# A change to a kernel

A Trainium2 kernel in raw Bass. Each change is traced through the code before it is run; then its result is given, and at the end why.

## The inputs

From the reference program:

~~~python
kernel_name = 'mk_perceiver_d1_seqx_r8_2c7224'
~~~

The reference program's inputs, by name, type and shape:

~~~text
x: float32 [64, 64, 128]
ctx_1024: float32 [64, 128, 128]
mask_Bx1x1xS2_ik0: int32 [64, 1, 1, 128]
L0_xattn_Wq: float32 [128, 128]
L0_xattn_bq: float32 [128]
L0_xattn_Wk: float32 [128, 128]
L0_xattn_bk: float32 [128]
L0_xattn_Wv: float32 [128, 128]
L0_xattn_bv: float32 [128]
L0_xattn_Wo: float32 [128, 128]
L0_xattn_bo: float32 [128]
L0_attn_Wq: float32 [128, 512]
L0_attn_Wk: float32 [128, 512]
L0_attn_Wv: float32 [128, 128]
L0_attn_Wg: float32 [128, 128]
L0_attn_Wgk1: float32 [128, 16]
L0_attn_Wgk2: float32 [16, 512]
L0_attn_bgk2: float32 [512]
L0_attn_Wo: float32 [128, 128]
L0_attn_gnw: float32 [32]
L0_ffn_router_w: float32 [128, 8]
L0_ffn_router_b: float32 [8]
L0_ffn_w1: float32 [8, 128, 1024]
L0_ffn_w2: float32 [8, 512, 128]
~~~

## The kernel

This version passes the check below. Parts that the changes do not touch are left out, as marked.

~~~python
from contextlib import ExitStack
import concourse.bass as bass
from concourse import mybir
F32 = mybir.dt.float32
BF16 = mybir.dt.bfloat16
I32 = mybir.dt.int32
ALU = mybir.AluOpType
ACT = mybir.ActivationFunctionType
AX = mybir.AxisListType
P = 128
B, SQ, D = 64, 64, 128
SK = 128
# ... lines 13 to 16 left out
NT = B * SQ // P
# ... lines 18 to 20 left out
def cross_attention(nc, rows, xres, ident, wts, slots, later, x, ctx_in, mask, Wq, bq, Wk, bk, Wv, bv, Wo, bo, ident_in, heads_in):
# ... lines 22 to 24 left out
    with ExitStack() as ctx:
        def sb(name, shape, dt=F32):
            return ctx.enter_context(nc.sbuf_tensor(name, shape, dt))
        def psum(name):
            return ctx.enter_context(nc.psum_tensor(name, [P, 512], F32))
# ... lines 30 to 52 left out
        on = sb("on", [P, 2, 64])
# ... lines 54 to 70 left out
        def run(eng, step, tail):
            for i in range(3):
                step(i, i % 2)
            with eng.Fori(3, NT - 3, 2) as i:
                step(i, 1)
                step(i + 1, 0)
            for i in range(NT - 3, NT):
                step(i, i % 2)
            tail(NT)
        def from_(i, k):
            return not isinstance(i, int) or i >= k
        def has(i, k):
            return not isinstance(i, int) or i + k < NT
# ... lines 84 to 104 left out
        def _(pool):
# ... lines 106 to 117 left out
            def power(i, p):
                pool.wait_ge(s["veps_ready"], i + 1)
                nc.gpsimd.tensor_tensor(rstd[:, p:p + 1], veps[:, p:p + 1], halfs[:, :], ALU.pow).then_inc(s["rstd_ready"], 1)
            def prepare(i, p):
# ... lines 122 to 126 left out
                nc.gpsimd.tensor_tensor(xres[:, bass.ds(i, 1), :], xres[:, bass.ds(i, 1), :],
                                        bor[:, :].rearrange("p (n d) -> p n d", n=1), ALU.add).then_inc(s["residual_ready"], 1)
# ... lines 129 to 155 left out
        def _(act):
# ... lines 157 to 172 left out
            def evacuate(i, u):
# ... lines 174 to 177 left out
                nc.scalar.activation(pts[:, u, :], PT[u % 2][:, :], ACT.Copy).then_inc(s["pt_out"], 1)
            def turned_out(i, p):
                act.wait_ge(s["turned"], i + 1)
                if from_(i, 2):
                    act.wait_ge(s["q_ready"], i - 1)
                nc.scalar.activation(xt[:, p, :], TB[:, 0:384], ACT.Copy).then_inc(s["turned_out"], 1)
# ... lines 184 to 188 left out
            def q_out(i, p):
                act.wait_ge(s["q_ready"], i + 1)
# ... lines 191 to 193 left out
            def ot_out(i):
                act.wait_ge(s["ot_ready"], i + 1)
                if from_(i, 1):
                    act.wait_ge(s["y_ready"], i)
                nc.scalar.activation(ot[:, :, :, :], KO[0:64, 256:512].rearrange("p (b t q) -> p t b q", b=2, t=2),
                                     ACT.Copy).then_inc(s["ot_out"], 1)
            def step(i, p):
# ... lines 201 to 205 left out
                if has(i, 1):
                    turned_out(i + 1, 1 - p)
                exp(i, 1)
                if has(i, 1):
# ... lines 210 to 212 left out
                if has(i, 1):
# ... lines 214 to 218 left out
            def tail(i):
                evacuate(i - 1, 2)
                ot_out(i - 2)
                evacuate(i - 1, 3)
                ot_out(i - 1)
            turned_out(0, 0)
            k_out(0, 0)
            q_out(0, 0)
            run(act, step, tail)
        @block.vector
        def _(dve):
# ... lines 230 to 245 left out
            def aggregate(i, p):
                nc.vector.bn_aggr(aggr[:, p, :], stats[:, p, :]).then_inc(s["aggr_ready"], 1)
                dve.wait_ge(s["aggr_ready"], i + 1)
                nc.vector.tensor_scalar(veps[:, p:p + 1], aggr[:, p, 1:2], EPS, None, ALU.add).then_inc(s["veps_ready"], 1)
            def scale(i, p):
                dve.wait_ge(s["rstd_ready"], i + 1)
                if from_(i, 2):
                    dve.wait_ge(s["turned"], i - 1)
                nc.vector.tensor_scalar(xn[:, p, :].rearrange("p (n d) -> p n d", n=1), xres[:, bass.ds(i, 1), :],
                                        aggr[:, p, 0:1], rstd[:, p:p + 1], ALU.subtract, ALU.mult).then_inc(s["xn_ready"], 1)
            def kv_out(i, p):
# ... lines 257 to 259 left out
                for b in range(2):
                    nc.vector.tensor_tensor(vx[:, p, b, :, 0:16],
                                            VY[:, P * b:P * b + P].rearrange("p (j w) -> p j w", j=8),
                                            bvr[:, :].rearrange("p (j w) -> p j w", j=8), ALU.add).then_inc(s["kv_out"], 1)
            def divide(i):
                dve.wait_ge(s["pv_ready"], NU * (i + 1))
                if from_(i, 1):
                    dve.wait_ge(s["ot_ready"], i)
                nc.vector.reciprocal(rc[:, :].rearrange("p (b j a) -> p b j a", b=2, j=8), o_ps[:, :, :, 16:17]).then_inc(s["rc_ready"], 1)
                dve.wait_ge(s["rc_ready"], i + 1)
                for t in range(2):
                    r = slice(64 * t, 64 * t + 64)
                    nc.vector.tensor_tensor(on[r, :, :].rearrange("p b (j d) -> p b j d", j=8), o_ps[r, :, :, 8 * t:8 * t + 8],
                                            rc[r, :].rearrange("p (b j a) -> p b j a", b=2, j=8).broadcast_to([64, 2, 8, 8]),
                                            ALU.mult).then_inc(s["on_ready"], 1)
            def add(i):
                dve.wait_ge(s["y_ready"], i + 1)
                dve.wait_ge(s["residual_ready"], i + 1)
                nc.vector.tensor_tensor(xres[:, bass.ds(i, 1), :], VY[:, 256:384].rearrange("p (n d) -> p n d", n=1),
                                        xres[:, bass.ds(i, 1), :], ALU.add).then_inc(s["x1_ready"], 1)
            def step(i, p):
                unit(i, 0)
                unit(i, 1)
                if from_(i, 2):
                    add(i - 2)
                if has(i, 2):
                    norm(i + 2, p)
                unit(i, 2)
                if has(i, 2):
# ... lines 289 to 291 left out
                if has(i, 1):
                    kv_out(i + 1, 1 - p)
                if has(i, 2):
                    scale(i + 2, p)
                unit(i, 3)
            def tail(i):
                add(i - 2)
                divide(i - 1)
                add(i - 1)
            dve.wait_ge(const_in, 16 * NCONST)
            dve.wait_ge(ones_set, 4)
            for i in range(2):
                norm(i, i)
                aggregate(i, i)
                scale(i, i)
            kv_out(0, 0)
            run(dve, step, tail)
        @block.tensor
        def _(pe):
# ... lines 311 to 328 left out
            def turn_prob(i, u):
# ... lines 330 to 333 left out
                for c in range(4):
                    last = nc.tensor.transpose(PT[u % 2][:, c * P:c * P + P], prob[:, u, c * P:c * P + P], ident[:, :])
                last.then_inc(s["pt_ready"], 1)
            def values(i, u, p):
# ... lines 338 to 341 left out
                if u == 0 and from_(i, 1):
                    pe.wait_ge(s["on_ready"], 2 * i)
# ... lines 344 to 348 left out
            def turn(i, p):
                pe.wait_ge(s["xn_ready"], i + 1)
                pe.wait_ge(tile_in[p], 48 * (half(i, p) + 1))
                if from_(i, 1):
                    pe.wait_ge(s["q_out"], i)
                for b in range(2):
                    nc.tensor.transpose(TB[:, b * P:b * P + P], cin[:, p, b, :], ident[:, :])
                nc.tensor.transpose(TB[:, 256:384], xn[:, p, :], ident[:, :]).then_inc(s["turned"], 1)
            def keys_values(i, p):
                pe.wait_ge(s["turned_out"], i + 1)
# ... lines 359 to 369 left out
            def queries(i, p):
                pe.wait_ge(s["turned_out"], i + 1)
                nc.tensor.matmul(TB[:, 384:512], wq[:, :], xt[:, p, 256:384], start=True, stop=True).then_inc(s["q_ready"], 1)
            def output_divided(i):
                pe.wait_ge(s["on_ready"], 2 * (i + 1))
                pe.wait_ge(s["k_out"], (i + 3) if has(i, 2) else NT)
            def turn_output(i):
                for b in range(2):
                    last = nc.tensor.transpose(KO[0:64, 256 + b * P:384 + b * P], on[:, b, :], ident[:, :])
                last.then_inc(s["ot_ready"], 1)
            def project(i):
                pe.wait_ge(s["ot_out"], i + 1)
                pe.wait_ge(s["kv_out"], 2 * (i + 3) if has(i, 2) else 2 * NT)
                for t in range(2):
                    last = nc.tensor.matmul(VY[:, 256:384], ot[:, t, :, :].rearrange("p b q -> p (b q)"), wo2[:, t, :],
                                            start=(t == 0), stop=(t == 1))
                last.then_inc(s["y_ready"], 1)
            def step(i, p):
# ... lines 388 to 395 left out
                if has(i, 1):
                    turn(i + 1, 1 - p)
                logits(i, 1, p)
                if has(i, 1):
                    queries(i + 1, 1 - p)
                if from_(i, 2):
                    project(i - 2)
# ... lines 403 to 405 left out
                if has(i, 1):
# ... lines 407 to 414 left out
            def tail(i):
# ... lines 416 to 421 left out
                project(i - 2)
# ... lines 423 to 425 left out
                project(i - 1)
            pe.wait_ge(const_in, 16 * NCONST)
            pe.wait_ge(ones_set, 4)
            turn(0, 0)
            keys_values(0, 0)
            queries(0, 0)
            run(pe, step, tail)
def linear_attention(nc, xres, ident, wts):
    HG, DK, DV, LR = 4, 128, 32, 16
    NB = B * SQ // 512
    T4 = 512 // P
    with ExitStack() as ctx:
        def sb(name, shape, dt=F32):
            return ctx.enter_context(nc.sbuf_tensor(name, shape, dt))
        def psum(name):
            return ctx.enter_context(nc.psum_tensor(name, [P, 512], F32))
        def sem(name):
            return ctx.enter_context(nc.semaphore(name))
        xt = sb("g_xt", [D, NB, 512])
        xs = sb("g_xs", [D, 512])
        low = sb("g_low", [LR + 1, NB, 512])
        val = sb("g_val", [P, NB, T4, P])
        silu = sb("g_silu", [P, NB, 512])
# ... lines 449 to 452 left out
        neg, mag = (sb("g_" + n, [P, 2, 512]) for n in ("neg", "mag"))
        cum, grow, decay = (sb("g_" + n, [P, 2, 512]) for n in ("cum", "grow", "decay"))
        qg, ki, am = (sb("g_" + n, [P, 2, 512]) for n in ("qg", "ki", "am"))
        gneg, gmag = sb("g_gneg", [P, 512]), sb("g_gmag", [P, 512])
# ... lines 457 to 482 stand in the diff
            return t[:, bass.ds(c, 1), :].rearrange("p a n -> p (a n)")
        @block.gpsimd
        def _(pool):
            nc.gpsimd.memset(halfs[:, :], -0.5).then_inc(s["set_up"], 1)
            nc.gpsimd.memset(low[:, :, :], 1.0).then_inc(s["set_up"], 1)
# ... lines 488 to 491 left out
            def keep(c):
                pool.wait_ge(s["turned_out"], c + 1)
                nc.gpsimd.tensor_copy(cols(xt, c), xs[:, :]).then_inc(s["x_kept"], 1)
            def power(c):
                pool.wait_ge(s["veps_ready"], c + 1)
                nc.gpsimd.tensor_tensor(rstd[:, :], veps[:, :], halfs[:, 0:T4], ALU.pow).then_inc(s["rstd_ready"], 1)
            def total(n, par):
                pool.wait_ge(s["log_ready"], n + 1)
                nc.gpsimd.tensor_tensor(neg[:, par, :], neg[:, par, :], mag[:, par, :], ALU.add).then_inc(s["tot_ready"], 1)
            def gate_total(c):
                pool.wait_ge(s["glog_ready"], c + 1)
                nc.gpsimd.tensor_tensor(gneg[:, :], gneg[:, :], gmag[:, :], ALU.add).then_inc(s["gsum_ready"], 1)
            def rms_power(c):
                pool.wait_ge(s["meps_ready"], c + 1)
# ... lines 506 to 531 stand in the diff
                act.wait_ge(s["turned"], c + 1)
                if from_(c, 1):
                    act.wait_ge(s["v_ready"], c)
                    act.wait_ge(s["x_kept"], c)
                nc.scalar.activation(xs[:, :], T[:, :], ACT.Copy).then_inc(s["turned_out"], 1)
            def low_out(c):
                act.wait_ge(s["low_ready"], c + 1)
                nc.scalar.activation(low[0:LR, bass.ds(c, 1), :].rearrange("p a n -> p (a n)"), T[0:LR, :], ACT.Copy).then_inc(s["low_out"], 1)
            def v_out(c):
                act.wait_ge(s["v_ready"], c + 1)
                nc.scalar.activation(val[:, bass.ds(c, 1), :, :].rearrange("p a t n -> p (a t n)"), V[:, :], ACT.Copy).then_inc(s["v_out"], 1)
            def front(n, par):
# ... lines 544 to 551 stand in the diff
                nc.scalar.activation(mag[:, par, :], mag[:, par, :], ACT.Ln, bias=1.0).then_inc(s["log_ready"], 1)
            def back(n, par):
                act.wait_ge(s["cum_ready"], n + 1)
                if not isinstance(n, int) or n >= 2:
                    act.wait_ge(s["ki_ready"], n - 1)
                nc.scalar.activation(decay[:, par, :], cum[:, par, :], ACT.Exp, scale=-1.0 / 16).then_inc(s["decay_ready"], 1)
                nc.scalar.activation(grow[:, par, :], cum[:, par, :], ACT.Exp, scale=1.0 / 16).then_inc(s["grow_ready"], 1)
            def gate_front(c):
                act.wait_ge(s["gate_ready"], c + 1)
                if from_(c, 1):
                    act.wait_ge(s["silu_ready"], c)
                nc.scalar.activation(gneg[:, :], T[:, :], ACT.Relu, scale=-1.0)
                nc.scalar.activation(gmag[:, :], T[:, :], ACT.Abs).then_inc(s["gmag_ready"], 1)
                act.wait_ge(s["gmag_ready"], c + 1)
                nc.scalar.activation(gmag[:, :], gmag[:, :], ACT.Exp, scale=-1.0).then_inc(s["gexp_ready"], 1)
                act.wait_ge(s["gexp_ready"], c + 1)
                nc.scalar.activation(gmag[:, :], gmag[:, :], ACT.Ln, bias=1.0).then_inc(s["glog_ready"], 1)
# ... lines 569 to 609 stand in the diff
                for t in range(T4):
                    last = nc.vector.bn_stats(stats[:, t, :], xres[:, bass.ds(c * T4 + t, 1), :].rearrange("p n d -> p (n d)"))
                last.then_inc(s["stats_ready"], 1)
                dve.wait_ge(s["stats_ready"], c + 1)
            def aggregate(c):
# ... lines 615 to 618 left out
                nc.vector.tensor_scalar(veps[:, :], aggr[:, :, 1], EPS, None, ALU.add).then_inc(s["veps_ready"], 1)
            def unit(n, par, c):
                dve.wait_ge(s["decay_ready"], n + 1)
                dve.wait_ge(s["q_ready"], n + 1)
                if not isinstance(n, int) or n >= 2:
                    dve.wait_ge(s["a_ready"], n - 1)
                nc.vector.scalar_tensor_tensor(out=qg[:, par, :], in0=Q[:, :], scalar=DK ** -0.5, in1=decay[:, par, :],
# ... lines 626 to 641 stand in the diff
                                          A[:, :].rearrange("p (t i) -> p t i", t=T4)).then_inc(s["am_ready"], 1)
            def make_silu(c):
                dve.wait_ge(s["gsig_ready"], c + 1)
                nc.vector.tensor_tensor(cols(silu, c), T[:, :], gneg[:, :], ALU.mult).then_inc(s["silu_ready"], 1)
            def mean_square(c):
                dve.wait_ge(s["sq_ready"], c + 1)
                nc.vector.tensor_reduce(ms[:, :], sq[:, :].rearrange("p (a v) -> p a v", v=DV), AX.X, ALU.add).then_inc(s["ms_ready"], 1)
                dve.wait_ge(s["ms_ready"], c + 1)
# ... lines 650 to 658 stand in the diff
                dve.wait_ge(s["ot_ready"], c + 1)
# ... lines 660 to 666 stand in the diff
                xb = xres[:, bass.ds(c * T4, T4), :]
                nc.vector.tensor_tensor(xb, V[:, :].rearrange("p (t n) -> p t n", t=T4), xb, ALU.add).then_inc(s["x2_ready"], 1)
            def scale(c):
                dve.wait_ge(s["rstd_ready"], c + 1)
                if from_(c, 1):
                    dve.wait_ge(s["turned"], c)
                for t in range(T4):
                    last = nc.vector.tensor_scalar(xn[:, t:t + 1, :], xres[:, bass.ds(c * T4 + t, 1), :],
                                                   aggr[:, t, 0:1], rstd[:, t:t + 1], ALU.subtract, ALU.mult)
                last.then_inc(s["xn_ready"], 1)
# ... lines 677 to 708 stand in the diff
                gate(c - 1)
                add(c - 1)
            dve.wait_ge(s["set_up"], NSET)
            dve.wait_ge(wts["loaded"], wts["nload"])
            for c in range(2):
                norm(c)
                aggregate(c)
                scale(c)
            make_silu(0)
            scan(0, 0)
            run(dve, step, tail)
        @block.tensor
# ... lines 721 to 729 stand in the diff
                last.then_inc(s["turned"], 1)
            def gate_low_rank(c):
                pe.wait_ge(s["turned_out"], c + 1)
                nc.tensor.matmul(T[0:LR, :], wts["wgk1"][:, :], xs[:, :], start=True, stop=True).then_inc(s["low_ready"], 1)
# ... lines 734 to 759 stand in the diff
                pe.wait_ge(s["ki_ready"], n + 1)
                if not isinstance(n, int) or n >= 1:
                    pe.wait_ge(s["am_ready"], n)
                for t in range(T4):
                    r = slice(t * P, t * P + P)
                    last = nc.tensor.matmul(A[:, r], ki[:, par, r], qg[:, par, r], start=True, stop=True)
                last.then_inc(s["a_ready"], 1)
# ... lines 767 to 773 stand in the diff
                                            start=True, stop=True)
# ... lines 775 to 790 stand in the diff
                last.then_inc(s["y_ready"], 1)
# ... lines 792 to 817 stand in the diff
                products(HG * c - 1, 1)
                outputs(HG * c - 2, 0, c - 1, 2)
                project(c - 2)
                outputs(HG * c - 1, 1, c - 1, 3)
                turn_output(c - 1)
                project(c - 1)
            pe.wait_ge(s["set_up"], NSET)
# ... lines 825 to 834 stand in the diff
    NS = (B * SQ + NE * (P - 1)) // P
    FC = F // P
    DEEP = 6
    NB, T4 = NT // 4, 4
    out_rows = out.rearrange("b s d -> (b s) d")
    slot_rows = slots.rearrange("(n p) w -> n p w", p=P)
    with ExitStack() as ctx:
        def sb(name, shape, dt=F32):
            return ctx.enter_context(nc.sbuf_tensor(name, shape, dt))
        def psum(name):
            return ctx.enter_context(nc.psum_tensor(name, [P, 512], F32))
# ... lines 846 to 864 left out
        XT, AT, Y, LG = psum("eXT"), psum("eAT"), psum("eY"), psum("eLG")
        HA, HG = [psum("eHA0"), psum("eHA1")], [psum("eHG0"), psum("eHG1")]
        s = {n: sem("e_" + n) for n in (
            "set_up", "stats_ready", "aggr_ready", "veps_ready", "rstd_ready", "xn_ready", "turned", "turned_out",
            "logits_ready", "route", "exp_ready", "ranks_ready", "chain", "sorted", "scattered", "rest_in", "who_ready",
            "sx_turned", "sx_out", "h_ready", "silu_ready", "act_ready", "at_ready", "at_out", "y_ready", "fin_ready",
# ... lines 871 to 873 left out
        def run(eng, step, tail):
            for j in range(DEEP):
                step(j, j, 0)
            with eng.Fori(1, (NS - 1) // DEEP, 1) as r:
                for b in range(DEEP):
                    step(r * DEEP + b, b, r)
            for j in range(NS - (NS - 1) % DEEP - 1, NS):
                step(j, j % DEEP, j // DEEP)
            tail(NS)
        def from_(j, k):
            return j >= k if isinstance(j, int) else True
        def has(j, k):
            return j + k < NS if isinstance(j, int) else True
        @block.sync
        def _(sp):
# ... lines 889 to 893 left out
            run(sp, load, lambda j: None)
        @block.gpsimd
        def _(pool):
# ... lines 897 to 899 left out
            for c in range(NB):
# ... lines 901 to 921 left out
            run(pool, store, all_stored)
        @block.scalar
        def _(act):
            for c in range(NB):
# ... lines 926 to 928 left out
                nc.scalar.activation(xt[:, :], XT[:, :], ACT.Copy).then_inc(s["turned_out"], 1)
# ... lines 930 to 932 left out
            def turned_out(j, p):
                act.wait_ge(s["sx_turned"], j + 1)
                if from_(j, 2):
                    act.wait_ge(s["h_ready"], j - 1)
                nc.scalar.activation(sxt[:, p, :], XT[:, 0:P], ACT.Copy).then_inc(s["sx_out"], 1)
            def silu(j, p):
# ... lines 939 to 941 left out
                nc.scalar.activation(act_a[:, p, :], HA[p][:, :], ACT.Silu).then_inc(s["silu_ready"], 1)
            def at_out(j, p):
# ... lines 944 to 946 left out
                nc.scalar.activation(act_t[:, p, :, :], AT[:, :].rearrange("p (c k) -> p c k", c=FC), ACT.Copy).then_inc(s["at_out"], 1)
            def step(j, b, r):
                p = b % 2
                if has(j, 1):
                    turned_out(j + 1, 1 - p)
                if from_(j, 1):
                    at_out(j - 1, 1 - p)
                silu(j, p)
            turned_out(0, 0)
            run(act, step, lambda j: at_out(j - 1, (NS - 1) % 2))
        @block.vector
        def _(dve):
            for c in range(NB):
# ... lines 960 to 967 left out
                nc.vector.tensor_scalar(veps[:, :], aggr[:, :, 1], EPS, None, ALU.add).then_inc(s["veps_ready"], 1)
# ... lines 969 to 980 left out
            dve.wait_ge(s["logits_ready"], NB)
            then(nc.vector.tensor_tensor(lg[:, :, :], LG[:, 0:NT * NE].rearrange("p (t e) -> p t e", e=NE),
                                         over(wts["rb"][:, :].rearrange("p (a e) -> p a e", a=1), [P, NT, NE]), ALU.add))
# ... lines 984 to 995 left out
            then(nc.vector.tensor_reduce(ssum[:, :], ex[:, :, :], AX.X, ALU.add))
# ... lines 997 to 999 left out
            then(nc.vector.tensor_tensor_scan(inc[:, :, :].rearrange("p e t -> p (e t)"), wts["again"][:, :],
                                              cnt[:, :, :].rearrange("p e t -> p (e t)"), 0.0, ALU.mult, ALU.add))
            then(nc.vector.tensor_scalar(numi[:, :], inc[:, :, NT - 1], float(P - 1), None, ALU.add))
            then(nc.vector.tensor_scalar(numi[:, :], numi[:, :], 7, None, ALU.arith_shift_right))
            then(nc.vector.tensor_copy(num[:, :], numi[:, :]))
            then(nc.vector.tensor_tensor_scan(ends[:, :], ones[:, :], num[:, :], 0.0, ALU.mult, ALU.add))
            then(nc.vector.tensor_tensor(base[:, :], ends[:, :], num[:, :], ALU.subtract))
            then(nc.vector.tensor_tensor(start[:, :, :].rearrange("p t e -> p e t"), inc[:, :, :], cnt[:, :, :], ALU.subtract))
            then(nc.vector.scalar_tensor_tensor(out=start[:, :, :], in0=over(base[:, :].rearrange("p (a e) -> p a e", a=1), [P, NT, NE]),
                                                scalar=float(P), in1=start[:, :, :], op0=ALU.mult, op1=ALU.add))
            then(nc.vector.tensor_tensor(start[:, :, :], LG[:, 0:256].rearrange("p (t e) -> p t e", e=NE), start[:, :, :], ALU.add))
            then(nc.vector.tensor_tensor(start[:, :, :], start[:, :, :], hot[:, :, :], ALU.mult))
            then(nc.vector.tensor_reduce(pos[:, :], start[:, :, :], AX.X, ALU.add))
# ... lines 1013 to 1015 left out
            then(nc.vector.tensor_reduce(who[:, :], below[:, :, :], AX.X, ALU.add))
            nc.vector.tensor_scalar(whoi[:, :], who[:, :], float(NE - 1), None, ALU.min).then_inc(s["who_ready"], 1)
            def gate(j, p):
                dve.wait_ge(s["silu_ready"], j + 1)
                if from_(j, 2):
                    dve.wait_ge(s["at_ready"], j - 1)
                nc.vector.tensor_tensor(act_h[:, p, :], HG[p][:, :], act_a[:, p, :], ALU.mult).then_inc(s["act_ready"], 1)
            def finish(j, b, r):
# ... lines 1024 to 1027 left out
                nc.vector.scalar_tensor_tensor(out=fin[:, b, :], in0=Y[:, 0:D], scalar=sx[:, b, 2 * D + 1:2 * D + 2],
                                               in1=sx[:, b, D:2 * D], op0=ALU.mult, op1=ALU.add).then_inc(s["fin_ready"], 1)
            def step(j, b, r):
                if from_(j, 2):
                    finish(j - 2, (b - 2) % DEEP, r if b >= 2 else r - 1)
                gate(j, b % 2)
            def tail(j):
                finish(j - 2, (NS - 2) % DEEP, (NS - 2) // DEEP)
                finish(j - 1, (NS - 1) % DEEP, (NS - 1) // DEEP)
            run(dve, step, tail)
        @block.tensor
        def _(pe):
            for c in range(NB + 1):
                if c < NB:
                    pe.wait_ge(s["xn_ready"], c + 1)
                    if c:
                        pe.wait_ge(s["turned_out"], c)
                    for t in range(T4):
                        last = nc.tensor.transpose(XT[:, t * P:t * P + P], rows[:, c * T4 + t, 0:D], ident[:, :])
                    last.then_inc(s["turned"], 1)
                if c < NB:
                    pe.wait_ge(s["turned_out"], c + 1)
# ... lines 1050 to 1054 left out
            nc.tensor.matmul(LG[:, 0:256], wts["before"][:, :], hot[:, :, :].rearrange("p t e -> p (t e)"), start=True, stop=True)
# ... lines 1056 to 1058 left out
            def turn(j, b, r):
                pe.wait_ge(sx_in[b], 16 * (r + 1))
                if from_(j, 1):
                    pe.wait_ge(s["sx_out"], j)
                nc.tensor.transpose(XT[:, 0:P], sx[:, b, 0:D], ident[:, :]).then_inc(s["sx_turned"], 1)
            def up(j, p):
# ... lines 1065 to 1070 left out
                nc.tensor.matmul(HG[p][:, :], sxt[:, p, :], wts["w1"][:, bass.ds(e, 1), F:2 * F].rearrange("p a f -> p (a f)"),
                                 start=True, stop=True).then_inc(s["h_ready"], 1)
            def turn_act(j, p):
# ... lines 1074 to 1076 left out
                for f in range(FC):
                    last = nc.tensor.transpose(AT[:, f * P:f * P + P], act_h[:, p, f * P:f * P + P], ident[:, :])
# ... lines 1079 to 1088 left out
            def step(j, b, r):
                p = b % 2
                if has(j, 1):
                    turn(j + 1, (b + 1) % DEEP, r if b < DEEP - 1 else r + 1)
                up(j, p)
                if from_(j, 1):
                    turn_act(j - 1, 1 - p)
                if from_(j, 2):
                    down(j - 2, p)
            def tail(j):
                down(j - 2, (NS - 2) % 2)
                turn_act(j - 1, (NS - 1) % 2)
                down(j - 1, (NS - 1) % 2)
            turn(0, 0, 0)
            run(pe, step, tail)
def layer(nc, t, out):
# ... lines 1105 to 1107 left out
    with ExitStack() as ctx:
# ... lines 1109 to 1112 left out
        ident = sb("ident", [P, P])
        wts = {"wq": sb("a_wq", [D, 512]), "wk": sb("a_wk", [D, 512]), "wv": sb("a_wv", [D, P]), "wg": sb("a_wg", [D, P]),
               "wo": sb("a_wo", [P, D]), "wgk1": sb("a_wgk1", [D, 16]), "wgk2": sb("a_wgk2", [17, 512]), "gnw": sb("a_gnw", [P, 1]),
               "causal": sb("causal", [P, P], I32), "w1": sb("w1", [D, NE, 2 * F]), "w2": sb("w2", [P, NE, F // P, D]),
               "rw": sb("rw", [D, NE]), "rb": sb("rb", [P, NE]), "order": sb("order", [P, NE]), "again": sb("again", [P, NE * NT]),
               "before": sb("before", [P, P]), "all": sb("all", [P, P]), "tiles": sb("tiles", [P, NS]),
               "token": sb("token", [P, NT], I32)}
        later = [(wts[k][:, :], t["L0_attn_" + n]) for k, n in (("wq", "Wq"), ("wk", "Wk"), ("wv", "Wv"), ("wg", "Wg"), ("wo", "Wo"), ("wgk1", "Wgk1"))]
        later += [(wts["wgk2"][0:16, :], t["L0_attn_Wgk2"]), (wts["wgk2"][16:17, :], t["L0_attn_bgk2"].rearrange("(a n) -> a n", a=1))]
        later += [(wts["gnw"][32 * h:32 * h + 32, :], t["L0_attn_gnw"].rearrange("(p a) -> p a", a=1)) for h in range(4)]
# ... lines 1123 to 1130 left out
        cross_attention(nc, rows, xres, ident, wts, slots, later, t["x"], t["ctx_1024"], t["mask_Bx1x1xS2_ik0"],
                        *(t["L0_xattn_" + n] for n in ("Wq", "bq", "Wk", "bk", "Wv", "bv", "Wo", "bo")), t["ident"], t["heads"])
        linear_attention(nc, xres, ident, wts)
        experts(nc, rows, xres, ident, wts, slots, out)
# ... lines 1135 to 1159 left out
~~~

## The check

Each version is built for the chip and then run in the instruction-level simulator with its race detector on. The run must end, and the outputs must be finite and agree with the reference within bounds. A version can fail by a data race, a semaphore race, a deadlock, NaN or inf, wrong values, a read of memory that it has not written, or a refusal by the build. The simulator fills memory that was never written with NaN and refuses most reads of bytes that still belong to an earlier tile. The race detector takes semaphore waits and drains, with what follows from them, as order. Queue order serves between TensorE's matmuls and transposes, except in the row-tile case below; on another engine it does not order a compute instruction's write after an earlier compute instruction's read, whatever the distance. It also counts as data races, when nothing orders them, two engines on one PSUM bank and 32-partition quadrant, reads included; two matmuls from different row tiles of one tiling mode into one bank and quadrant; and two Pool instructions in which different Q7 cores both read or both write the same 16 partitions, the cores being counted from each operand's start partition. A wait on an engine's compute instruction covers its earlier compute instructions. Most reads of SBUF or PSUM bytes last written under another tensor's name are refused, padding included.

## Change 1, to the kernel above

~~~diff
--- before.py
+++ after.py
@@ -457,26 +457,25 @@
         sq, on, og = sb("g_sq", [P, 512]), sb("g_on", [P, 512]), sb("g_og", [P, 512])
         ms, meps, rms = sb("g_ms", [P, 16]), sb("g_meps", [P, 16]), sb("g_rms", [P, 16])
         halfs = sb("g_halfs", [P, 16])
-        Z = [psum("gZ0"), psum("gZ1")]
-        Q, K, A, O, T, V = (psum("g" + n) for n in "QKAOTV")
+        Z, Q, K, A, O, T, U, V = (psum("g" + n) for n in "ZQKAOTUV")
         s = {n: sem("g_" + n) for n in (
             "set_up", "x_kept", "stats_ready", "aggr_ready", "veps_ready", "rstd_ready", "xn_ready", "turned", "turned_out", "low_ready",
             "low_out", "v_ready", "v_out", "gate_ready", "gmag_ready", "gexp_ready", "glog_ready", "gsum_ready", "gsig_ready",
             "silu_ready", "z_ready", "mag_ready", "exp_ready", "log_ready", "tot_ready", "cum_ready", "grow_ready",
-            "decay_ready", "q_ready", "k_ready", "qg_ready", "ki_ready", "a_ready", "am_ready", "o_ready", "sq_ready",
+            "decay_ready", "q_ready", "k_ready", "qg_ready", "ki_ready", "a_ready", "am_ready", "o_ready", "o_out", "sq_ready",
             "ms_ready", "meps_ready", "rms_ready", "on_ready", "ot_ready", "og_ready", "y_ready", "x2_ready")}
         NSET = 7
         block = ctx.enter_context(nc.Block())
         def run(eng, step, tail):
-            step(0)
-            step(1)
-            with eng.Fori(2, NB - 2, 1) as c:
+            for c in range(3):
+                step(c)
+            with eng.Fori(3, NB - 2, 1) as c:
                 step(c)
             step(NB - 2)
             step(NB - 1)
             tail(NB)
         def from_(c, k):
-            return c >= k if isinstance(c, int) else k <= 2
+            return c >= k if isinstance(c, int) else k <= 3
         def has(c, k):
             return c + k < NB if isinstance(c, int) else k <= 2
         def cols(t, c):
@@ -506,26 +505,23 @@
                 nc.gpsimd.tensor_tensor(rms[:, :], meps[:, :], halfs[:, :], ALU.pow).then_inc(s["rms_ready"], 1)
             def step(c):
                 for h in range(HG):
-                    if h < 2 or has(c, 1):
-                        total(HG * c + h + 2, h % 2)
+                    if h == 3 and from_(c, 1):
+                        rms_power(c - 1)
+                    if h == 0 or has(c, 1):
+                        total(HG * c + h + 3, (h + 1) % 2)
                     if h == 0 and has(c, 1):
                         keep(c + 1)
                     if h == 1 and has(c, 2):
                         power(c + 2)
-                    if h == 2:
-                        if from_(c, 1):
-                            rms_power(c - 1)
-                        if has(c, 1):
-                            gate_total(c + 1)
-            def tail(c):
-                rms_power(c - 1)
+                    if h == 2 and has(c, 1):
+                        gate_total(c + 1)
             power(0)
+            power(1)
             keep(0)
             gate_total(0)
-            total(0, 0)
-            total(1, 1)
-            power(1)
-            run(pool, step, tail)
+            for n in range(3):
+                total(n, n % 2)
+            run(pool, step, lambda c: rms_power(c - 1))
         @block.scalar
         def _(act):
             def turned_out(c):
@@ -544,8 +540,8 @@
                 act.wait_ge(s["z_ready"], n + 1)
                 if not isinstance(n, int) or n >= 2:
                     act.wait_ge(s["cum_ready"], n - 1)
-                nc.scalar.activation(neg[:, par, :], Z[par][:, :], ACT.Relu, scale=-1.0)
-                nc.scalar.activation(mag[:, par, :], Z[par][:, :], ACT.Abs).then_inc(s["mag_ready"], 1)
+                nc.scalar.activation(neg[:, par, :], Z[:, :], ACT.Relu, scale=-1.0)
+                nc.scalar.activation(mag[:, par, :], Z[:, :], ACT.Abs).then_inc(s["mag_ready"], 1)
                 act.wait_ge(s["mag_ready"], n + 1)
                 nc.scalar.activation(mag[:, par, :], mag[:, par, :], ACT.Exp, scale=-1.0).then_inc(s["exp_ready"], 1)
                 act.wait_ge(s["exp_ready"], n + 1)
@@ -569,41 +565,43 @@
             def gate_sigmoid(c):
                 act.wait_ge(s["gsum_ready"], c + 1)
                 nc.scalar.activation(gneg[:, :], gneg[:, :], ACT.Exp, scale=-1.0).then_inc(s["gsig_ready"], 1)
-            def square(c):
+            def o_out(c):
                 act.wait_ge(s["o_ready"], HG * (c + 1))
                 if from_(c, 1):
+                    act.wait_ge(s["ot_ready"], c)
                     act.wait_ge(s["ms_ready"], c)
-                nc.scalar.activation(sq[:, :], O[:, :], ACT.Square).then_inc(s["sq_ready"], 1)
+                nc.scalar.activation(on[:, :], O[:, :], ACT.Copy).then_inc(s["o_out"], 1)
+                act.wait_ge(s["o_out"], c + 1)
+                nc.scalar.activation(sq[:, :], on[:, :], ACT.Square).then_inc(s["sq_ready"], 1)
             def step(c):
                 for h in range(HG):
                     n = HG * c + h
-                    if h < 2 or has(c, 1):
-                        front(n + 2, h % 2)
-                    if h == 1 and from_(c, 1):
-                        square(c - 1)
+                    if h == 1 and has(c, 1):
+                        low_out(c + 1)
+                    if h == 3 and has(c, 1):
+                        v_out(c + 1)
                     if h < 3 or has(c, 1):
                         back(n + 1, (h + 1) % 2)
-                    if has(c, 1):
-                        if h == 0:
-                            turned_out(c + 1)
-                        if h == 1:
-                            low_out(c + 1)
-                        if h == 2:
-                            gate_front(c + 1)
-                        if h == 3:
-                            v_out(c + 1)
-                            gate_sigmoid(c + 1)
-            def tail(c):
-                square(c - 1)
+                    if h == 0 and has(c, 1):
+                        turned_out(c + 1)
+                    if h == 2 and from_(c, 1):
+                        o_out(c - 1)
+                    if h == 0 or has(c, 1):
+                        front(n + 3, (h + 1) % 2)
+                    if h == 2 and has(c, 1):
+                        gate_front(c + 1)
+                    if h == 3 and has(c, 1):
+                        gate_sigmoid(c + 1)
             turned_out(0)
             low_out(0)
+            front(0, 0)
             gate_front(0)
             v_out(0)
             gate_sigmoid(0)
-            front(0, 0)
             front(1, 1)
             back(0, 0)
-            run(act, step, tail)
+            front(2, 0)
+            run(act, step, lambda c: o_out(c - 1))
         @block.vector
         def _(dve):
             def norm(c):
@@ -626,16 +624,16 @@
                                                op0=ALU.mult, op1=ALU.mult).then_inc(s["qg_ready"], 1)
                 dve.wait_ge(s["grow_ready"], n + 1)
                 dve.wait_ge(s["k_ready"], n + 1)
+                if not isinstance(n, int) or n >= 1:
+                    dve.wait_ge(s["a_ready"], n)
+                if not isinstance(n, int) or n >= 3:
+                    dve.wait_ge(s["o_ready"], n - 2)
                 nc.vector.tensor_tensor(ki[:, par, :], K[:, :], grow[:, par, :], ALU.mult).then_inc(s["ki_ready"], 1)
             def scan(n, par):
                 dve.wait_ge(s["tot_ready"], n + 1)
                 if not isinstance(n, int) or n >= 2:
                     dve.wait_ge(s["grow_ready"], n - 1)
                 nc.vector.tensor_tensor_scan(cum[:, par, :], reset[:, :], neg[:, par, :], 0.0, ALU.mult, ALU.add).then_inc(s["cum_ready"], 1)
-            def mask_waits(n):
-                dve.wait_ge(s["a_ready"], n + 1)
-                if not isinstance(n, int) or n >= 2:
-                    dve.wait_ge(s["o_ready"], n - 1)
             def mask(n, par):
                 nc.vector.copy_predicated(am[:, par, :].rearrange("p (t i) -> p t i", t=T4),
                                           wts["causal"][:, :].rearrange("p (a i) -> p a i", a=1).broadcast_to([P, T4, P]),
@@ -650,9 +648,7 @@
                 nc.vector.tensor_scalar(meps[:, :], ms[:, :], 1.0 / DV, EPS, ALU.mult, ALU.add).then_inc(s["meps_ready"], 1)
             def over_rms(c):
                 dve.wait_ge(s["rms_ready"], c + 1)
-                if from_(c, 1):
-                    dve.wait_ge(s["ot_ready"], c)
-                nc.vector.tensor_tensor(on[:, :].rearrange("p (a v) -> p a v", v=DV), O[:, :].rearrange("p (a v) -> p a v", v=DV),
+                nc.vector.tensor_tensor(on[:, :].rearrange("p (a v) -> p a v", v=DV), on[:, :].rearrange("p (a v) -> p a v", v=DV),
                                         rms[:, :].rearrange("p (a b) -> p a b", b=1).broadcast_to([P, 16, DV]),
                                         ALU.mult).then_inc(s["on_ready"], 1)
             def gate(c):
@@ -660,7 +656,7 @@
                 dve.wait_ge(s["silu_ready"], c + 1)
                 if from_(c, 1):
                     dve.wait_ge(s["y_ready"], c)
-                nc.vector.scalar_tensor_tensor(out=og[:, :], in0=T[:, :], scalar=wts["gnw"][:, :], in1=cols(silu, c),
+                nc.vector.scalar_tensor_tensor(out=og[:, :], in0=U[:, :], scalar=wts["gnw"][:, :], in1=cols(silu, c),
                                                op0=ALU.mult, op1=ALU.mult).then_inc(s["og_ready"], 1)
             def add(c):
                 dve.wait_ge(s["y_ready"], c + 1)
@@ -677,32 +673,34 @@
             def step(c):
                 for h in range(HG):
                     n = HG * c + h
+                    if h < 3 or has(c, 1):
+                        scan(n + 1, (h + 1) % 2)
                     unit(n, h % 2, c)
                     if h > 0 or from_(c, 1):
-                        mask_waits(n - 1)
-                    if h < 3 or has(c, 1):
-                        scan(n + 1, (h + 1) % 2)
-                    if h > 0 or from_(c, 1):
                         mask(n - 1, (h + 1) % 2)
-                    if h == 1 and from_(c, 2):
-                        add(c - 2)
-                    if h == 2 and from_(c, 1):
-                        mean_square(c - 1)
-                        over_rms(c - 1)
-                    if h == 3:
-                        if has(c, 1):
-                            make_silu(c + 1)
-                        if from_(c, 1):
-                            gate(c - 1)
+                    if h == 0 and from_(c, 2):
+                        gate(c - 2)
                     if h == 0 and has(c, 2):
                         norm(c + 2)
                     if h == 1 and has(c, 2):
                         aggregate(c + 2)
-                    if h == 2 and has(c, 2):
-                        scale(c + 2)
+                    if h == 2:
+                        if has(c, 2):
+                            scale(c + 2)
+                        if from_(c, 1):
+                            mean_square(c - 1)
+                    if h == 3:
+                        if from_(c, 1):
+                            over_rms(c - 1)
+                        if has(c, 1):
+                            make_silu(c + 1)
+                        if from_(c, 2):
+                            add(c - 2)
             def tail(c):
-                mask_waits(HG * c - 1)
+                dve.wait_ge(s["a_ready"], HG * c)
+                dve.wait_ge(s["o_ready"], HG * c - 2)
                 mask(HG * c - 1, 1)
+                gate(c - 2)
                 add(c - 2)
                 mean_square(c - 1)
                 over_rms(c - 1)
@@ -721,9 +719,7 @@
         def _(pe):
             def turn(c):
                 pe.wait_ge(s["xn_ready"], c + 1)
-                if from_(c, 3) or not isinstance(c, int):
-                    pe.wait_ge(s["og_ready"], c - 2)
-                elif from_(c, 1):
+                if from_(c, 1):
                     pe.wait_ge(s["silu_ready"], c)
                 for t in range(T4):
                     last = nc.tensor.transpose(T[:, t * P:t * P + P], xn[:, t, :], ident[:, :])
@@ -734,26 +730,27 @@
             def gate_values(c):
                 pe.wait_ge(s["low_out"], c + 1)
                 nc.tensor.matmul(T[:, :], wts["wg"][:, :], xs[:, :], start=True, stop=True).then_inc(s["gate_ready"], 1)
-                if from_(c, 3) or not isinstance(c, int):
-                    pe.wait_ge(s["x2_ready"], c - 2)
-                elif from_(c, 1):
+                if from_(c, 4) or not isinstance(c, int):
+                    pe.wait_ge(s["x2_ready"], c - 3)
+                if from_(c, 1):
                     pe.wait_ge(s["v_out"], c)
                 for t in range(T4):
                     last = nc.tensor.matmul(V[:, t * P:t * P + P], xs[:, t * P:t * P + P], wts["wv"][:, :], start=True, stop=True)
                 last.then_inc(s["v_ready"], 1)
-            def log_gates(n, par, c, h):
-                nc.tensor.matmul(Z[par][:, :], wts["wgk2"][:, h * P:h * P + P], cols(low, c), start=True, stop=True).then_inc(s["z_ready"], 1)
-            def queries_keys(n, c, h):
+            def log_gates(c, h):
+                nc.tensor.matmul(Z[:, :], wts["wgk2"][:, h * P:h * P + P], cols(low, c), start=True, stop=True).then_inc(s["z_ready"], 1)
+            def queries(n, c, h):
                 if h == 0:
                     pe.wait_ge(s["x_kept"], c + 1)
                 if not isinstance(n, int) or n >= 1:
                     pe.wait_ge(s["qg_ready"], n)
                 nc.tensor.matmul(Q[:, :], wts["wq"][:, h * P:h * P + P], cols(xt, c), start=True, stop=True).then_inc(s["q_ready"], 1)
+            def keys(n, c, h):
                 if not isinstance(n, int) or n >= 1:
                     pe.wait_ge(s["ki_ready"], n)
-                if h < 2 or has(c, 1):
-                    pe.wait_ge(s["mag_ready"], n + 1)
-                    if h == 2:
+                if h == 0 or has(c, 1):
+                    pe.wait_ge(s["mag_ready"], n + 3)
+                    if h == 1:
                         pe.wait_ge(s["low_out"], c + 2)
                 nc.tensor.matmul(K[:, :], wts["wk"][:, h * P:h * P + P], cols(xt, c), start=True, stop=True).then_inc(s["k_ready"], 1)
             def products(n, par):
@@ -767,7 +764,7 @@
             def outputs(n, par, c, h):
                 pe.wait_ge(s["am_ready"], n + 1)
                 if h == 0 and from_(c, 1):
-                    pe.wait_ge(s["on_ready"], c)
+                    pe.wait_ge(s["o_out"], c)
                 for t in range(T4):
                     last = nc.tensor.matmul(O[:, t * P + h * DV:t * P + h * DV + DV], am[:, par, t * P:t * P + P],
                                             val[:, bass.ds(c, 1), t, h * DV:h * DV + DV].rearrange("p a v -> p (a v)"),
@@ -775,16 +772,15 @@
                 last.then_inc(s["o_ready"], 1)
             def turn_output(c):
                 pe.wait_ge(s["on_ready"], c + 1)
-                pe.wait_ge(s["silu_ready"], c + 3 if has(c, 2) else NB)
-                if isinstance(c, int) and c == NB - 1:
+                if from_(c, 1):
                     pe.wait_ge(s["og_ready"], c)
                 for t in range(T4):
-                    last = nc.tensor.transpose(T[:, t * P:t * P + P], on[:, t * P:t * P + P], ident[:, :])
+                    last = nc.tensor.transpose(U[:, t * P:t * P + P], on[:, t * P:t * P + P], ident[:, :])
                 last.then_inc(s["ot_ready"], 1)
             def project(c):
                 pe.wait_ge(s["og_ready"], c + 1)
-                pe.wait_ge(s["v_out"], c + 3 if has(c, 2) else NB)
-                if isinstance(c, int) and c == NB - 1:
+                pe.wait_ge(s["v_out"], c + 4 if not isinstance(c, int) or c + 4 < NB else NB)
+                if isinstance(c, int) and c >= NB - 2:
                     pe.wait_ge(s["x2_ready"], c)
                 for t in range(T4):
                     last = nc.tensor.matmul(V[:, t * P:t * P + P], og[:, t * P:t * P + P], wts["wo"][:, :], start=True, stop=True)
@@ -792,26 +788,26 @@
             def step(c):
                 for h in range(HG):
                     n = HG * c + h
-                    queries_keys(n, c, h)
-                    if h < 2:
-                        log_gates(n + 2, h % 2, c, h + 2)
-                    elif has(c, 1):
-                        log_gates(n + 2, h % 2, c + 1, h - 2)
+                    queries(n, c, h)
                     if h > 0 or from_(c, 1):
                         products(n - 1, (h + 1) % 2)
+                    if h == 0 and has(c, 1):
+                        turn(c + 1)
+                    keys(n, c, h)
+                    if h == 0:
+                        log_gates(c, 3)
+                    elif has(c, 1):
+                        log_gates(c + 1, h - 1)
                     if h > 1:
                         outputs(n - 2, h % 2, c, h - 2)
                     elif from_(c, 1):
                         outputs(n - 2, h % 2, c - 1, h + 2)
-                    if h == 0:
-                        if from_(c, 2):
-                            project(c - 2)
-                        if has(c, 1):
-                            turn(c + 1)
+                    if h == 0 and has(c, 1):
+                        gate_low_rank(c + 1)
                     if h == 1 and has(c, 1):
-                        gate_low_rank(c + 1)
-                    if h == 2 and has(c, 1):
                         gate_values(c + 1)
+                    if h == 3 and from_(c, 2):
+                        project(c - 2)
                     if h == 3 and from_(c, 1):
                         turn_output(c - 1)
             def tail(c):
@@ -825,10 +821,13 @@
             pe.wait_ge(wts["loaded"], wts["nload"])
             turn(0)
             gate_low_rank(0)
+            pe.wait_ge(s["low_out"], 1)
+            log_gates(0, 0)
             gate_values(0)
-            pe.wait_ge(s["low_out"], 1)
-            log_gates(0, 0, 0, 0)
-            log_gates(1, 1, 0, 1)
+            pe.wait_ge(s["mag_ready"], 1)
+            log_gates(0, 1)
+            pe.wait_ge(s["mag_ready"], 2)
+            log_gates(0, 2)
             run(pe, step, tail)
 def experts(nc, rows, xres, ident, wts, slots, out):
     NE, F = 8, 512
~~~

### Trace

1. Hunks in order.
 - PSUM: `Z` becomes one bank, and `U` is new. Semaphore `o_out` is added. Trips 0, 1 and 2 are peeled, and `from_` allows k <= 3.
 - Pool: `total` runs three units ahead, `rms_power(c - 1)` moves to h=3, and `power(1)` moves forward.
 - ACT: `front` reads the single Z. `square` becomes `o_out` (O to `on`, then `on` to `sq`). Step and prologue are reordered.
 - DVE: `mask_waits` goes and two waits enter `unit`. `over_rms` works in place on `on`, and `gate` reads U. `scan` comes first, `gate(c-2)` at h=0, `add(c-2)` at h=3.
 - PE: new waits in `turn`, `gate_values`, `keys`, `outputs`, `turn_output` and `project`. `log_gates` runs three ahead, and the order is new.

2. Space and legality. Z, Q, K, A, O, T, U, V are eight tensors of 2 KiB per partition, which fills the eight banks exactly. SBUF does not grow. Pool touches no PSUM operand, and `on` is fp32 in SBUF.

3. Indices. NB = 4096/512 = 8, so n runs 0..31. The Fori covers c = 3, 4, 5, then come 6 and 7. `from_(c,3)` is true throughout the loop, and `has(c,2)` reaches at most 7. `log_gates(c,3)` at h=0 is unit n+3. `log_gates(c+1,h-1)` is 4c+4+h-1 = n+3. The last is 31, at c=7, h=0.

4. Can the single Z be overwritten early? The write of unit n+3 follows `pe.wait_ge(s["mag_ready"], n + 3)` in `keys`, so `front(n+2)` has finished Relu and Abs. In the prologue, unit 1 waits for mag 1 and unit 2 for mag 2; unit 3 at n=0 waits for 3. At n=28 it waits for 31. Low columns for c+1 are covered by low_out c+2 at h=1, after PE issued `gate_low_rank(c+1)` at the end of h=0. Closed.

5. Does the prologue close a cycle? ACT runs turned_out, low_out, front(0), gate_front(0). PE issues `gate_values(0)` before waiting for mag 1, so gate_ready 1 arrives. Pool runs both powers, keep, gate_total(0), totals. `power(1)` needs veps_ready 2, which DVE gives after scale(0) and aggregate(1); neither needs Pool beyond power(0). `scale(1)` needs turned 1, from PE's first instruction group. `front(2)` needs cum_ready 1 and z_ready 3, both reachable. Could `power(1)` overwrite rstd while scale(0) reads it? The increment for veps_ready 2 comes from a later DVE instruction than scale(0), and the wait covers that.

6. neg, mag, cum, decay. `front(n+3)` waits for cum_ready n+2, which is scan(n+1), last reader of that neg half; `total(n+1)` precedes it. `scan(n+1)` waits for grow_ready n, so both Exps of back(n-1) are over. `back(n+1)` waits for ki_ready n, so unit(n-1) is over.

7. qg, ki, am and A after the removal of `mask_waits`. Unit n waits for a_ready n before ki, so products(n-1) is done. Mask(n-1) follows that wait, so its A data is ready. Its am half was last read by outputs(n-3), covered by `o_ready >= n-2`. At n=3 that is 1. In the tail the waits are a_ready 32 and o_ready 30, so outputs(29) is finished before mask(31). The next products(n) waits for am_ready n. PE issues products(n-1) between queries(n) and keys(n), needing only ki_ready n and am_ready n-1 from DVE's slot n-1, so the new wait makes no cycle.

8. O, on, sq. O's first write for group c follows o_out c. ACT `o_out(c-1)` in step c, h=2 needs o_ready 4c, from PE at h=1 (outputs(4c-1)), while PE waits for it only at h=2. The write to `on` follows ot_ready c, after the last transpose read it, and ms_ready c frees sq. Copy to Square has its own o_out wait. `over_rms` writes `on` after DVE has waited for sq_ready, so Square's read is over. All O columns are written by four heads of 32 in each of four blocks.

9. ms, meps and rms. `over_rms(c-1)` waited for rms_ready, whose Pool instruction waited for meps_ready; this orders the later ms write after the earlier meps read. The next rms write follows meps_ready c+1, issued behind the earlier over_rms. This holds in the tail too.

10. T and U. T now serves only the forward path: `turn(c)` waits for silu_ready c, the last reader of the gate logits. U is rewritten in `turn_output(c)` after og_ready c, thus after gate(c-1). The og buffer follows y_ready c. PE step c, h=3 needs og_ready c-1, from DVE h=0 of that step. DVE `gate(c-2)` needs ot_ready c-1, from PE's previous h=3. No cycle.

11. V, middle trip c=4. gate_values(5) waits for x2_ready 2 (add(1), step 3, after project(1)) and v_out 5. project(2) waits for v_out 6, which is v_out(5) in ACT's h=3, before the rest of that slot. Early trip: project(0) in step 2 waits for v_out 4, and gate_values(4) in step 3 waits for x2_ready 1.

12. V, last trips. project(4) in step 6 waits for v_out 8. project(5) in step 7 has no x2 wait, since 5 < NB-2, and there is no gate_values(8). Can it overwrite V while add(4) reads? It waits for og_ready 6, given by gate(5) at DVE step 7, h=0. add(4) stands earlier on DVE, in step 6, h=3, and a wait on an engine's compute instruction covers its earlier compute instructions. project(6) and project(7) wait for x2_ready 6 and 7, and add(5) is in step 7.

13. val. outputs(4c) begins at h=2. gate_values(c+1) at h=1 waits for v_out c+1, so val[c] is ready; in step 7, the wait for 8 in project(4) covers val[7]. For c=0, gate_values(1) waits for v_out 1.

14. Remaining slots. Pool's rms_power(c-1) at h=3 needs mean_square from DVE h=2, itself after o_out at ACT h=2. Total(4c+4), needed by DVE's scan at h=3, was issued at Pool h=1. make_silu(c+1) needs gate_sigmoid after front(4c+6), whose Z write is before project on PE. Tail: products(31), outputs(30), project(6), outputs(31), turn_output(7), project(7) meet DVE's mask(31), gate(6), add(6), mean_square(7) without a circle.

15. Forecast: no fault was found. The riskiest new access is project(5)'s write to V in step 7 against add(4); `pe.wait_ge(s["og_ready"], c + 1)` closes it through DVE order. The values remain the same arithmetic, with O copied in fp32. A pass is expected.

Verdict before the run: it passes the check (chance of passing: 92 in 100).

### Result

The version passed the check.

## Why change 1 passed

A near version deadlocked:

~~~text
DeadlockException: Deadlock detected!
simulate(): machine quiescent with 19 timeline(s) still parked — deadlock:
  core 0 I-1906: parked on SemWait { wait: SyncWait { sync_type: semaphore, id: 157, ant_name: Some("g_log_ready"), wait_mode: sem_ge_imm, wait_value: Some(3), wait_reg: None }, receive_overhead_ns: 35 }
  core 0 I-2052: parked on SemWait { wait: SyncWait { sync_type: semaphore, id: 159, ant_name: Some("g_cum_ready"), wait_mode: sem_ge_imm, wait_value: Some(1), wait_reg: None }, receive_overhead_ns: 8 }
[cut]
~~~

From that version to this one:

~~~diff
--- before.py
+++ after.py
@@ -517,9 +517,9 @@
                         gate_total(c + 1)
             power(0)
+            power(1)
             keep(0)
             gate_total(0)
             for n in range(3):
                 total(n, n % 2)
-            power(1)
             run(pool, step, lambda c: rms_power(c - 1))
         @block.scalar
@@ -780,5 +780,5 @@
             def project(c):
                 pe.wait_ge(s["og_ready"], c + 1)
-                pe.wait_ge(s["v_out"], c + 4 if has(c, 3) else NB)
+                pe.wait_ge(s["v_out"], c + 4 if not isinstance(c, int) or c + 4 < NB else NB)
                 if isinstance(c, int) and c >= NB - 2:
                     pe.wait_ge(s["x2_ready"], c)
~~~

The prologue is the delicate place. Pool now runs three totals ahead, and `total(2)` needs `log_ready` 3, hence `front(2, 0)`. ACT issues that after `back(0, 0)`, which waits for `cum_ready` 1 from DVE's `scan(0, 0)`. DVE reaches the scan only after `scale(1)`, which waits for `rstd_ready` 2, and then `make_silu(0)`. The line `power(1)`, ahead of `keep(0)`, supplies that increment before any total can block Pool; `gate_total(0)` ahead of the totals serves the silu.

In the near version `power(1)` stood behind the three totals. Pool waits at `log_ready` 3 and ACT likely at `back(0, 0)`'s `cum_ready` 1, the two printed waits. DVE's wait at `scale(1)` closes the circle; it is inferred, as the message is cut.

The second hunk removes another deadlock that the first would hide. For a loop index `has(c, 3)` returns `k <= 2`, false, so `project(1)` would wait for `v_out` 8 in step 3. PE has then issued values only through group 4, for a count of 5. That stall was not run alone. The changed test gives `c + 4` in the loop, 5 for `project(1)`.

The rule comes from the code: each engine passes its waits in program order.

On a chip. No chip run of this version is shown, and a pass in the simulator leaves that open.

The trace in hindsight. The forecast was right. Step 5 decided the prologue: it placed both powers first on Pool and found `scale(1)` supplied. Its "both reachable" for `cum_ready` 1 leaves out `make_silu(0)`, which `gate_total(0)` ahead of the totals and `gate_sigmoid(0)` serve. Step 11 recounts correctly: `project(2)` waits for 6 and `project(0)` for 4. Step 12 correctly finds `add(4)` before `gate(5)` on DVE. The pass settles, for the simulator, the doubts about circles in steps 5, 7, 10 and 14 and about V in steps 11 and 12. Step 5 rests in part on left-out lines: its claim that `aggregate(1)` needs nothing more from Pool depends on lines 615 to 618, the part of `aggregate` that is not printed.

To carry over. When a prologue is deepened so that one engine runs more units ahead, follow every wait of the added unit through the other engines' prologues and check that nothing they need sits behind it on the same queue. When a wait count uses a helper such as `has`, evaluate it for the loop index as well as for integers.
